# A change to a kernel

A Trainium2 kernel in raw Bass. Each change is traced through the code before it is run; then its result is given, and at the end why.

## The inputs

From the reference program:

~~~python
kernel_name = 'mk_seq_preln_d1_jaxref_r8_177d91'
~~~

The reference program's inputs, by name, type and shape:

~~~text
L0_attn_x: float32 [4, 1024, 128]
L0_attn_W_x: float32 [128, 96]
L0_attn_W_dt: float32 [64, 128]
L0_attn_b_dt: float32 [128]
L0_attn_A_log: float32 [128, 16]
L0_attn_D: float32 [128]
L0_attn_W_out: float32 [128, 128]
L0_attn_b_out: float32 [128]
L0_ffn_routing_W: float32 [8, 128]
L0_ffn_expert_bias: float32 [8]
L0_ffn_sW1: float32 [128, 64]
L0_ffn_sb1: float32 [64]
L0_ffn_sW2: float32 [64, 128]
L0_ffn_sb2: float32 [128]
L0_ffn_rW1: float32 [8, 128, 64]
L0_ffn_rb1: float32 [8, 64]
L0_ffn_rW2: float32 [8, 64, 128]
L0_ffn_rb2: float32 [8, 128]
~~~

## The kernel

This version passes the check below. Parts that the changes do not touch are left out, as marked.

~~~python
from contextlib import ExitStack
import concourse.bass as bass
from concourse import mybir
ALU = mybir.AluOpType
ACT = mybir.ActivationFunctionType
AX = mybir.AxisListType
F32 = mybir.dt.float32
I32 = mybir.dt.int32
BF16 = mybir.dt.bfloat16
P = 128
FREE = 1
LN_EPS = 1e-5
LOG_TINY = 27.631021115928547
UNDERFLOW = -104.0
# ... lines 15 to 24 stand in the diff
    B, L, DM = x.shape
    R = W_dt.shape[0]
    N = A_log.shape[1]
    E, _, H = rW1.shape
    T = L // P
    TT = TAIL // P
    TH = T // 2
    HT = TH * P
    TB = B * TT
    J = T // TT
    U = 2 * J
    UA = U - 2
    NB = E * H // P
    NK = NB + 1
    EB = P // H
    GR = 3 * E + 1
    KX = H + GR
    SEG = TAIL + 1
    assert DM == P and H == 64 and N == 16 and L % HT == 0 and B == 4
    offs, total = [], 0
    for _, ns, w, _ in CLASSES:
# ... lines 46 to 52 stand in the diff
            return ctx.enter_context(nc.sbuf_tensor(name, shape, dt))
        def sem(name):
            return ctx.enter_context(nc.semaphore(name))
        bank = ctx.enter_context(nc.psum_tensor("bank", [P, 8, 512], F32))
# ... lines 57 to 68 left out
        cwout = sb("cwout", [P, P])
        alog = sb("alog", [P, N])
        aneg = sb("aneg", [P, N])
        aval = sb("aval", [P, N])
        dcol = sb("dcol", [P, 1])
        bdt = sb("bdt", [P, 1])
        bout = sb("bout", [P, P])
# ... lines 76 to 84 left out
        xa = sb("xa", [P, J, B, TT, P])
        ra = sb("ra", [P, J, B, TT, P])
        tst = sb("tst", [P, TB, 6])
        tmv = sb("tmv", [P, TB, 2])
        trs = sb("trs", [P, TB])
        txn = sb("txn", [P, TB, P])
        txT = sb("txT", [P, TB, P])
# ... lines 92 to 94 left out
        tdl = sb("tdl", [P, B, SEG])
        tsu = sb("tsu", [P, B, SEG])
        tw = sb("tw", [P, B, TAIL])
        tbc = sb("tbc", [P, TB, 2 * N])
        gprod = sb("gprod", [P, N, B])
        gmax = sb("gmax", [P, 1])
        gmx1 = sb("gmx1", [1, 1])
# ... lines 102 to 107 stand in the diff
        rs1 = sb("rs1", [P, UA, TH])
        xT1 = sb("xT1", [P, 2, TH, P])
        st2 = sb("st2", [P, 2, TH, 6])
        mv2 = sb("mv2", [P, 2, TH, 2])
        rs2 = sb("rs2", [P, 2, TH])
        xn2 = sb("xn2", [P, 2, TH, P])
# ... lines 114 to 148 left out
        gmv = sb("gmv", [P, T, 2])
        grs = sb("grs", [P, T])
# ... lines 151 to 154 left out
        def sems(names):
            return [sem(n) for n in names.split()]
        ld_wx, ld_wout, ld_small, ld_bout, ld_ffn1, ld_ffn2, ld_rw = \
            sems("ld_wx ld_wout ld_small ld_bout ld_ffn1 ld_ffn2 ld_rw")
        ld_x = [sem(f"ld_x{j}") for j in range(J)]
        stored = sems("stored0 stored1")
        zeroed, consts, consts2, picked, wxT_t, wxT_c, wcomb_p, wcomb_c, rwT_p, rwT_c, dwout_c, avg_p, cwout_c = \
            sems("zeroed consts consts2 picked wxT_t wxT_c wcomb_p wcomb_c rwT_p rwT_c dwout_c avg_p cwout_c")
# ... lines 163 to 170 stand in the diff
        g_zero, g_su, g_w, g_col, g_BC, g_a, g_s, g_v, g_h, g_hs, g_zc, g_y, g_o, g_res, g_yT = \
            sems("g_zero g_su g_w g_col g_BC g_a g_s g_v g_h g_hs g_zc g_y g_o g_res g_yT")
        s_st, s_mv, s_ve, s_rs, s_o, s_x1 = sems("s_st s_mv s_ve s_rs s_o s_x1")
        n_st, n_mv, n_ve, n_rs, n_xn = sems("n_st n_mv n_ve n_rs n_xn")
        turned, turn_read = sems("turned turn_read")
        r_p, r_lg, r_ab, r_ex, r_ln, r_pos, r_u, r_u1, r_rc, r_l1, r_q, r_tq, r_spq, r_sp, r_lnsp, r_act = \
            sems("r_p r_lg r_ab r_ex r_ln r_pos r_u r_u1 r_rc r_l1 r_q r_tq r_spq r_sp r_lnsp r_act")
# ... lines 178 to 180 left out
        f_up, f_silu, f_gT, f_cf, f_g, f_dn, f_out = sems("f_up f_silu f_gT f_cf f_g f_dn f_out")
# ... lines 182 to 185 left out
        GENERAL = 1
# ... lines 187 to 190 left out
        def past(eng, semaphore, count):
            if not (isinstance(count, int) and count <= 0):
                eng.wait_ge(semaphore, count)
# ... lines 194 to 196 left out
        def unit(t, u):
            h = B // 2 * (u % 2)
            return t[:, u // 2, h:h + B // 2, :, :].rearrange("p b s d -> p (b s) d")
# ... lines 200 to 211 stand in the diff
            _, ns, w, _ = CLASSES[c]
            return t[:, offs[c]:offs[c] + ns * B * w]
        def wide(t, c):
            _, ns, w, _ = CLASSES[c]
            return flat(t, c).rearrange("p (n b w) -> p n b w", n=ns, b=B)
        def chunk(t, c, i):
            v = flat(t, c)
            return v[:, ROWS * i:min(ROWS * (i + 1), v.shape[1])]
        yT = wide(fv, 0)[:, 0]
        banks = bank[:, :, :].rearrange("p k n -> p (k n)")
        def psum_class(c):
            _, ns, w, first = CLASSES[c]
# ... lines 224 to 227 left out
        def _(sp):
# ... lines 229 to 261 left out
        def _(pool):
# ... lines 263 to 269 left out
            pool.memset(logt[:, :], LOG_TINY).then_inc(consts, 1)
            pool.memset(mask[:, :], 1.0).then_inc(zeroed, 1)
            pool.memset(tdl[:, :, TAIL:SEG], 0.0).then_inc(consts, 1)
            pool.wait_ge(zeroed, 2)
            pool.memset(mask[:, TAIL::SEG], 0.0).then_inc(consts, 1)
            def inv_sqrt(rs, mv, n, mv_ready, sum_ready, ready, u):
                pool.wait_ge(mv_ready, u + 1)
# ... lines 277 to 327 stand in the diff
            for e in range(E):
                pool.memset(ramp[:, e:e + 1], float(E - e)).then_inc(consts2, 1)
            pool.wait_ge(zeroed, 4)
            pool.affine_select(out=identb[:, :], in_=identb[:, :], compare_op=ALU.not_equal, fill=1.0,
                               base=0, pattern=[[-1, P]], channel_multiplier=1).then_inc(consts2, 1)
            for i in range(3):
                if i:
                    pool.wait_ge(picked, i)
# ... lines 336 to 345 stand in the diff
                pool.tensor_scalar(lgr[:, :, :], lg[:, :, :], 0.0, None, ALU.max).then_inc(r_pos, 1)
                pool.wait_ge(r_ex, v)
                pool.tensor_scalar(lgu[:, :, :], lge[:, :, :], 1.0, -1.0, ALU.add, ALU.add).then_inc(r_u, 1)
                pool.wait_ge(r_u, v)
                pool.tensor_scalar(lgu[:, :, :], lgu[:, :, :], TINY, None, ALU.max).then_inc(r_u1, 1)
                pool.wait_ge(r_ln, v)
                pool.tensor_scalar(lgq[:, :, :], lga[:, :, :], TINY, None, ALU.add).then_inc(r_l1, 1)
                pool.wait_ge(r_rc, v)
                pool.wait_ge(r_l1, v)
                pool.tensor_tensor(lgq[:, :, :], lgq[:, :, :], lgu[:, :, :], ALU.mult).then_inc(r_q, 1)
                pool.wait_ge(r_q, v)
                pool.tensor_tensor(lgq[:, :, :], lgq[:, :, :], lge[:, :, :], ALU.mult).then_inc(r_tq, 1)
                pool.wait_ge(r_tq, v)
                pool.wait_ge(r_pos, v)
                pool.tensor_tensor(lgq[:, :, :], lgq[:, :, :], lgr[:, :, :], ALU.add).then_inc(r_spq, 1)
                pool.wait_ge(r_spq, v)
                pool.tensor_scalar(lsp[:, :, :], lgq[:, :, :], LEAST, None, ALU.max).then_inc(r_sp, 1)
            sums = [0]
            def add(dst, a, b):
                pool.tensor_tensor(dst, a, b, ALU.add).then_inc(t_sum, 1)
                sums[0] += 1
# ... lines 367 to 402 stand in the diff
            pool.sem_inc(t_yall, 1)
            norm2(6)
            norm2(7)
            softplus(3)
        @block.scalar
        def _(act):
# ... lines 409 to 426 left out
            def evac1(u):
                past(act, s_o, u - 1)
                turn_out("first", u, xT1[:, u % 2, :, :].rearrange("p t q -> p (t q)"))
# ... lines 430 to 457 left out
            logarithm(0)
            logarithm(1)
# ... lines 460 to 465 stand in the diff
                    act.wait_ge(multiplied, 1 + sum(q[1] >= MANY for q in CLASSES[:c]))
                    op = act.activation(flat(dst, c), flat(dst, c), func, **bias)
                else:
                    for n in range(ns):
                        op = act.activation(wide(dst, c)[:, n], src, func,
                                            scale=aval[:, k0 + n:k0 + n + 1], **bias)
                op.then_inc(ready, 1)
            act.wait_ge(t_dl, 2)
# ... lines 474 to 482 stand in the diff
                    act.wait_ge(g_tp, b + 1)
                    act.copy(gxT[:, :, :].rearrange("p t q -> p (t q)"), two(0)).then_inc(g_xT, 1)
# ... lines 485 to 494 left out
                    with act.Fori(0, N) as n:
                        i = N * b + n
                        act.wait_ge(g_col, 3 * i + 3)
                        act.wait_ge(g_h, i + FREE)
                        act.activation(gd[:, :], gdl[:, 0:L], ACT.Exp, scale=gan[:, :]).then_inc(g_a, 1)
                        act.wait_ge(g_hs, i + FREE)
# ... lines 501 to 517 stand in the diff
                act.wait_ge(r_lg, v)
                act.activation(lga[:, :, :], lg[:, :, :], ACT.Abs).then_inc(r_ab, 1)
# ... lines 520 to 523 left out
            def roots(j):
                v = j + 1
                act.wait_ge(r_sp, v)
                act.activation(lga[:, :, :], lsp[:, :, :], ACT.Ln).then_inc(r_lnsp, 1)
                act.wait_ge(r_lnsp, v)
                act.activation(gact[:, :, :], lga[:, :, :], ACT.Exp, scale=0.5).then_inc(r_act, 1)
                act.preload_act_table_set("silu_and_others")
# ... lines 531 to 536 left out
            def silu(u, k):
                act.wait_ge(f_up, NK * u + k + 1)
                src = bank[:, 2 + (NK * u + k) % 2, :]
                if k < NB:
                    past(act, f_g, NB * (u - 1) + k + 1)
                    act.activation(hs[:, k, :], src, ACT.Silu, bias=b1[:, k:k + 1]).then_inc(f_silu, 1)
                else:
                    past(act, f_dn, u - 1)
# ... lines 545 to 568 stand in the diff
        def _(pe):
            pe.wait_ge(consts, 2)
            pe.wait_ge(ld_wx, 32)
            pe.transpose(bank[0:R, 7, 0:P], wx[:, 0:R], ident[:, :]).then_inc(wxT_t, 1)
            pe.wait_ge(wxT_c, 1)
            pe.matmul(bank[:, 2, 0:P], wxT[:, :], wdt[:, :], start=True, stop=True).then_inc(wcomb_p, 1)
            pe.wait_ge(dwout_c, 1)
            pe.matmul(bank[:, 4, 0:P], average[:, :], dwout[:, :], start=True, stop=True).then_inc(avg_p, 1)
            def turn(kind, u, tile, ready, count):
                pe.wait_ge(ready, count)
                past(pe, turn_read, turn_no(kind, u) - 1)
                for t in range(TH):
                    mm = pe.transpose(bank[:, 0, P * t:P * t + P], tile(t), ident[:, :])
                mm.then_inc(turned, 1)
            def turn1(u):
                turn("first", u, lambda t: unit(xa, u)[:, t, :], ld_x[u // 2], 16 * B)
            def turn2(u):
                turn("second", u, lambda t: xn2[:, u % 2, t, :], n_xn, u + 1)
            def turn_gates(u):
                pe.wait_ge(r_cf, u // 2 + 1)
                pe.wait_ge(turn_read, turn_no("gates", u) - 1)
                for t in range(TH):
                    mm = pe.matmul(bank[0:GR, 0, P * t:P * t + P], g3[:, u // 2 % 2, TH * (u % 2) + t, :],
                                   identb[:, :], start=True, stop=True)
                mm.then_inc(turned, 1)
# ... lines 594 to 607 stand in the diff
                        q = TH * (u - UA) + t
                        pe.matmul(dst, txT[:, q, :], dwout[:, :], start=True, stop=False)
                        mm = pe.matmul(dst, yT[:, q // TT, P * (q % TT):P * (q % TT) + P], wout[:, :],
                                       start=False, stop=True)
                mm.then_inc(s_o, 1)
            for k in range(2):
                for j in range(TB // 2):
                    q = TB // 2 * k + j
                    pe.wait_ge(t_xn, q + 1)
                    mm = pe.transpose(bank[:, 5 + k, P * j:P * j + P], txn[:, q, :], ident[:, :])
                mm.then_inc(t_tp, 1)
            turn1(0)
            pe.wait_ge(wcomb_c, 1)
            for k in range(2):
                pe.wait_ge(t_xT, k + 1)
                pe.matmul(bank[:, 2 + k, :], wcomb[:, :],
# ... lines 624 to 639 stand in the diff
                pe.wait_ge(turn_read, 4)
                pe.wait_ge(s_x1, 2)
                pe.wait_ge(t_bc, 1)
                with pe.Fori(0, B) as b:
                    pe.wait_ge(g_xn, b + 1)
                    for t in range(T):
                        mm = pe.transpose(banks[:, P * t:P * t + P], gxn[:, t, :], ident[:, :])
                    mm.then_inc(g_tp, 1)
                    pe.wait_ge(g_xT, b + 1)
                    for k in range(2):
                        mm = pe.matmul(bank[:, 2 + k, :], wcomb[:, :],
# ... lines 651 to 653 left out
                    for t in range(T):
                        mm = pe.matmul(bank[:, 4, 2 * N * t:2 * N * (t + 1)], gxT[:, t, :],
# ... lines 656 to 658 left out
                    with pe.Fori(0, N) as n:
# ... lines 660 to 662 left out
                        for s in range(2):
                            for t in range(T):
                                mm = pe.transpose(banks[:, 1024 * (1 + s) + P * t:1024 * (1 + s) + P * t + P],
# ... lines 666 to 668 left out
                    for t in range(T):
                        mm = pe.matmul(banks[:, 3072 + P * t:3072 + P * t + P], gy[:, t, :], wout[:, :],
# ... lines 671 to 673 left out
            def spread(c, column, dst, first, last):
                k0, ns, w, _ = CLASSES[c]
                rows = min(w, P)
                lo = P - rows
                for at in range(first, last, rows):
                    n, b, s = at // w // B, at // w % B, at % w // P
                    src = tbc[lo:P, TT * b + TT - max(1, w // P) + s, column + k0 + n:column + k0 + n + 1]
                    mm = pe.transpose(dst[:, at - first:at - first + rows], src.to_broadcast([rows, P]),
                                      ident[lo:P, lo:P])
                return mm
# ... lines 684 to 693 stand in the diff
                past(pe, r_lg, u // 2)
                at = TH * E * (u % 2)
                for t in range(TH):
                    mm = pe.matmul(bank[:, 7, at + E * t:at + E * t + E], xT2[:, u % 4, P * t:P * t + P],
                                   rwT[:, :], start=True, stop=True)
                mm.then_inc(r_p, 1)
            def up(u, k):
                j = NK * u + k
                m = P if k < NB else H
                past(pe, f_silu, j - 1)
                pe.matmul(bank[0:m, 2 + j % 2, :], w1[:, P * k:P * k + m], xT2[:, u % 4, :],
                          start=True, stop=True).then_inc(f_up, 1)
            def gates_up(u, k):
                j = NB * u + k
                if k == 0:
                    pe.wait_ge(f_gT, u + 1)
                past(pe, f_g, j - 1)
# ... lines 711 to 789 stand in the diff
                dve.sem_inc(used, FREE)
            dve.wait_ge(ld_x[J - 1], 16 * B)
            for b in range(B):
                for s in range(TT):
                    q = TT * b + s
                    dve.bn_stats(tst[:, q, :], xa[:, J - 1, b, s, :]).then_inc(t_st, 1)
            for q in range(TB):
# ... lines 797 to 809 left out
            def stats1(u):
                dve.wait_ge(ld_x[u // 2], 16 * B)
                moments(u, xa, st1, mv1, u, s_st, s_mv)
            def stats2(u):
                moments(u, ra, st2, mv2, u % 2, n_st, n_mv)
            def scale2(u):
                if u >= 2:
                    dve.wait_ge(turned, turn_no("second", u - 2))
                dve.wait_ge(n_rs, u + 1)
                for t in range(TH):
                    q = dve.tensor_scalar(xn2[:, u % 2, t, :], unit(ra, u)[:, t, :], mv2[:, u % 2, t, 0:1],
                                          rs2[:, u % 2, t:t + 1], ALU.subtract, ALU.mult)
                q.then_inc(n_xn, 1)
            dve.wait_ge(t_rs, 1)
            for q in range(TB):
                dve.tensor_scalar(txn[:, q, :], xa[:, J - 1, q // TT, q % TT, :], tmv[:, q, 0:1],
                                  trs[:, q:q + 1], ALU.subtract, ALU.mult).then_inc(t_xn, 1)
            dve.wait_ge(avg_p, 1)
            dve.wait_ge(dwout_c, 1)
# ... lines 829 to 834 stand in the diff
                else:
                    dve.wait_ge(t_ab, 1)
# ... lines 837 to 842 stand in the diff
                seqs = slice(B // 2 * k, B // 2 * (k + 1))
                dve.wait_ge(t_ln, k + 1)
                dve.tensor_tensor(tdl[:, seqs, 0:TAIL], tre[:, seqs, :], tab[:, seqs, :], ALU.add)\
                   .then_inc(t_dl, 1)
                dve.wait_ge(t_dl, k + 1)
                backwards = slice(B // 2 * SEG - 1, None, -1)
                dve.tensor_tensor_scan(tsu[:, seqs, :].rearrange("p b w -> p (b w)")[:, backwards],
# ... lines 850 to 854 left out
            for c, (k0, ns, w, _) in enumerate(CLASSES):
                gp = dve.tensor_tensor(gprod[:, k0:k0 + ns, :],
                                       aval[:, k0:k0 + ns].unsqueeze(2).to_broadcast([P, ns, B]),
                                       tsu[:, :, TAIL - w].unsqueeze(1).to_broadcast([P, ns, B]), ALU.mult)
            gp.then_inc(t_gp, 1)
            dve.wait_ge(t_gp, 1)
            dve.tensor_reduce(gmax[:, :], gprod[:, :, :].rearrange("p n b -> p (n b)"), AX.X, ALU.max)\
               .then_inc(t_gm, 1)
            dve.wait_ge(t_gt, 1)
# ... lines 864 to 884 stand in the diff
                for j in range(J):
                    dve.wait_ge(ld_x[j], 16 * B)
                dve.wait_ge(res_init, UA)
                dve.memset(gdl[:, L:L + 1], 0.0).then_inc(g_zero, 1)
                with dve.Fori(0, B) as b:
                    for t in range(T):
                        dve.bn_stats(gst[:, t, :], xa[:, t // TT, b, t % TT, :]).then_inc(g_st, 1)
# ... lines 892 to 942 left out
            def scan_inputs(c):
                _, ns, w, _ = CLASSES[c]
                dve.wait_ge(t_w, 1)
                dve.wait_ge(t_B, c + 1)
                dve.tensor_tensor(wide(fv, c), psum_class(c).rearrange("p (n b w) -> p n b w", n=ns, b=B),
                                  tw[:, :, TAIL - w:TAIL].unsqueeze(1).to_broadcast([P, ns, B, w]),
                                  ALU.mult).then_inc(t_v, 1)
            def scan(c):
                dve.wait_ge(t_v, c + 1)
# ... lines 952 to 963 stand in the diff
                dve.tensor_tensor(dst[:, :, :], a, b, op).then_inc(ready, 1)
                dve.wait_ge(ready, v)
            def most(dst, src, ready, v):
                dve.tensor_reduce(dst[:, :], src[:, :, :], AX.X, ALU.max).then_inc(ready, 1)
                dve.wait_ge(ready, v)
            def choose(j):
# ... lines 970 to 991 left out
            def settle(j):
                v = j + 1
                dve.wait_ge(r_act, v)
                small(ALU.mult, gval, oh1[:, :, :], gact[:, :, :], r_val, v)
                if j >= 2:
                    dve.wait_ge(turned, turn_no("gates", 2 * j - 3))
                part = [g3[:, j % 2, :, E * i:E * (i + 1)] for i in range(3)]
                dve.tensor_copy(part[0], gval[:, :, :]).then_inc(r_hi, 1)
                dve.wait_ge(r_hi, v)
                small(ALU.subtract, grest, gval[:, :, :], part[0], r_rem, v)
                dve.tensor_copy(part[1], grest[:, :, :]).then_inc(r_mid, 1)
                dve.wait_ge(r_mid, v)
                dve.tensor_tensor(part[2], grest[:, :, :], part[1], ALU.subtract).then_inc(r_cf, 1)
            def gate(u, k):
                j = NB * u + k
                past(dve, f_dn, u - 1)
                dve.wait_ge(f_cf, j + 1)
                dve.wait_ge(f_silu, NK * u + k + 1)
                dve.tensor_tensor(gt[:, u % 2, k, :], hs[:, k, :], bank[:, 4 + j % 2, :], ALU.mult)\
                   .then_inc(f_g, 1)
            def residual2(u):
                dve.wait_ge(f_dn, u + 1)
                past(dve, stored[u % 2], 16 * B // 2 * (u // 2))
                dve.tensor_tensor(yo[:, u % 2, :, :], unit(ra, u),
                                  bank[:, 6, :].rearrange("p (t q) -> p t q", t=TH), ALU.add)\
                   .then_inc(f_out, 1)
            stats2(0)
            stats2(1)
            scan_inputs(0)
            scale2(0)
# ... lines 1022 to 1065 stand in the diff
_INS = ['L0_attn_x', 'L0_attn_W_x', 'L0_attn_W_dt', 'L0_attn_b_dt', 'L0_attn_A_log', 'L0_attn_D',
        'L0_attn_W_out', 'L0_attn_b_out', 'L0_ffn_routing_W', 'L0_ffn_expert_bias', 'L0_ffn_sW1',
        'L0_ffn_sb1', 'L0_ffn_sW2', 'L0_ffn_sb2', 'L0_ffn_rW1', 'L0_ffn_rb1', 'L0_ffn_rW2', 'L0_ffn_rb2']
def kernel(**inputs):
# ... lines 1070 to 1079 left out
    shape = arrays["in_L0_attn_x"].shape
# ... lines 1081 to 1084 left out
~~~

## The check

Each version is built for the chip and then run in the instruction-level simulator with its race detector on. The run must end, and the outputs must be finite and agree with the reference within bounds. A version can fail by a data race, a semaphore race, a deadlock, NaN or inf, wrong values, a read of memory that it has not written, or a refusal by the build. The simulator fills memory that was never written with NaN and refuses most reads of bytes that still belong to an earlier tile.

## Change 1, to the kernel above

~~~diff
--- before.py
+++ after.py
@@ -15,10 +15,9 @@
 TAKEN = -1e30
 TINY = 1e-30
 LEAST = 1e-18
-CLASSES = [(0, 1, 256, 2), (1, 2, 128, 4), (3, 4, 64, 2), (7, 8, 32, 4), (15, 1, 32, 6)]
+CLASSES = [(0, 1, 256, 2), (1, 2, 128, 4), (3, 4, 64, 4), (7, 8, 32, 4), (15, 1, 32, 4)]
 TAIL = 256
 ROWS = 512
-C_CHUNKS = [2, 2, 3, 2]
 MANY = 8
 def build(nc, x, W_x, W_dt, b_dt, A_log, D, W_out, b_out, routing_W, expert_bias,
           sW1, sb1, sW2, sb2, rW1, rb1, rW2, rb2, out):
@@ -46,7 +45,7 @@
         offs.append(total)
         total += ns * B * w
     CHUNKS = [(c, i) for c, (_, ns, w, _) in enumerate(CLASSES) for i in range(-(-ns * B * w // ROWS))]
-    assert sum(C_CHUNKS) == len(CHUNKS) and 2 * len(C_CHUNKS) == U
+    assert len(CHUNKS) == 9 and U == 8
     ctx = ExitStack()
     with ctx:
         def sb(name, shape, dt=F32):
@@ -102,6 +101,7 @@
         flag = sb("flag", [1, 1], I32)
         fa = sb("fa", [P, total])
         fs = sb("fs", [P, total])
+        cs = sb("cs", [P, 2, ROWS])
         fv = sb("fv", [P, total])
         st1 = sb("st1", [P, UA, TH, 6])
         mv1 = sb("mv1", [P, UA, TH, 2])
@@ -163,8 +163,8 @@
         aneg_c, aval_c, res_init = sems("aneg_c aval_c res_init")
         t_st, t_mv, t_ve, t_rs, t_xn, t_tp, t_xT, t_z, t_ab, t_ex, t_re, t_ln, t_dl, t_su, t_w = \
             sems("t_st t_mv t_ve t_rs t_xn t_tp t_xT t_z t_ab t_ex t_re t_ln t_dl t_su t_w")
-        t_bcp, t_bc, t_gp, t_gm, t_gt, t_g1, t_flag, t_B, t_C, t_v, t_pa, t_ps, t_a, t_a0, t_s, t_h, t_hs = \
-            sems("t_bcp t_bc t_gp t_gm t_gt t_g1 t_flag t_B t_C t_v t_pa t_ps t_a t_a0 t_s t_h t_hs")
+        t_bcp, t_bc, t_gp, t_gm, t_gt, t_g1, t_flag, t_B, t_C, t_v, t_pa, t_ps, t_a, t_a0, t_s, t_h, t_cs, t_cw = \
+            sems("t_bcp t_bc t_gp t_gm t_gt t_g1 t_flag t_B t_C t_v t_pa t_ps t_a t_a0 t_s t_h t_cs t_cw")
         t_zc, t_sum, t_yall = sems("t_zc t_sum t_yall")
         g_st, g_mv, g_ve, g_rs, g_xn, g_tp, g_xT, g_z, g_bcp, g_bc, g_ab, g_ex, g_re, g_ln, g_dl = \
             sems("g_st g_mv g_ve g_rs g_xn g_tp g_xT g_z g_bcp g_bc g_ab g_ex g_re g_ln g_dl")
@@ -200,12 +200,14 @@
         def seq(v):
             return v.rearrange("p j s d -> p (j s) d")
         TURNS = [("first", 0), ("first", 1), ("first", 2), ("first", 3), ("second", 0), ("second", 1),
-                 ("first", 4), ("first", 5), ("gates", 0)]
+                 ("first", 4), ("gates", 0), ("first", 5)]
         for u in range(U):
             if u % 2 and u + 1 < U:
                 TURNS += [("second", u + 1), ("second", u + 2)]
             if u + 1 < U:
                 TURNS += [("gates", u + 1)]
+        def out_bank(u):
+            return 6 if u == 1 else 1
         def turn_no(kind, u):
             return TURNS.index((kind, u)) + 1
         def flat(t, c):
@@ -277,51 +279,6 @@
                 pool.tensor_tensor(rs, mv, epsv[:, 0:n], ALU.add).then_inc(sum_ready, 1)
                 pool.wait_ge(sum_ready, u + 1)
                 pool.tensor_tensor(rs, rs, mhalf[:, 0:n], ALU.pow).then_inc(ready, 1)
-            pool.wait_ge(consts, 4)
-            inv_sqrt(trs[:, :], tmv[:, :, 1], TB, t_mv, t_ve, t_rs, 0)
-            def norm1(u):
-                inv_sqrt(rs1[:, u, :], mv1[:, u, :, 1], TH, s_mv, s_ve, s_rs, u)
-            def norm2(u):
-                inv_sqrt(rs2[:, u % 2, :], mv2[:, u % 2, :, 1], TH, n_mv, n_ve, n_rs, u)
-            def with_bias(u):
-                pool.wait_ge(ld_x[u // 2], 16 * B)
-                pool.tensor_tensor(unit(ra, u), unit(xa, u),
-                                   bout[:, :].unsqueeze(1).to_broadcast([P, TH, P]),
-                                   ALU.add).then_inc(res_init, 1)
-            norm1(0)
-            pool.wait_ge(ld_bout, 16)
-            for u in range(4):
-                with_bias(u)
-            norm1(1)
-            pool.wait_ge(t_dl, 2)
-            pool.wait_ge(t_xT, 2)
-            pool.tensor_tensor(tw[:, :, :], tdl[:, :, 0:TAIL],
-                               txT[:, :, :].rearrange("p (b s) q -> p b (s q)", b=B),
-                               ALU.mult).then_inc(t_w, 1)
-            def times_A(dst, src, c, ready):
-                k0, ns, w, _ = CLASSES[c]
-                pool.tensor_tensor(wide(dst, c), src.unsqueeze(1).to_broadcast([P, ns, B, w]),
-                                   aval[:, k0:k0 + ns].unsqueeze(2).unsqueeze(3).to_broadcast([P, ns, B, w]),
-                                   ALU.mult).then_inc(ready, 1)
-            pool.wait_ge(aval_c, 1)
-            many = [c for c in range(len(CLASSES)) if CLASSES[c][1] >= MANY]
-            for c in many:
-                times_A(fa, tdl[:, :, TAIL - CLASSES[c][2]:TAIL], c, t_pa)
-            pool.wait_ge(t_su, 2)
-            for c in many:
-                times_A(fs, tsu[:, :, SEG - CLASSES[c][2]:SEG], c, t_ps)
-            for u in range(4, UA):
-                with_bias(u)
-            pool.wait_ge(t_flag, 1)
-            with pool.If(pool.value_load(flag[0:1, 0:1], min_val=0, max_val=1) == GENERAL):
-                with pool.Fori(0, B) as b:
-                    inv_sqrt(grs[:, :], gmv[:, :, 1], T, g_mv, g_ve, g_rs, b)
-                pool.wait_ge(g_res, 2 * B)
-            norm2(0)
-            norm2(1)
-            for c, (_, ns, w, _) in enumerate(CLASSES):
-                pool.wait_ge(t_a, c + 1)
-                pool.memset(flat(fa, c)[:, 0::w], 0.0).then_inc(t_a0, 1)
             pool.memset(identb[:, :], 0.0).then_inc(zeroed, 1)
             pool.memset(pick[:, :, :], 0.0).then_inc(zeroed, 1)
             pool.memset(g3[:, :, :, GR - 1:GR], 1.0).then_inc(consts2, 1)
@@ -336,10 +293,66 @@
                 pool.affine_select(out=pick[:, :, :], in_=pick[:, :, :], compare_op=ALU.not_equal, fill=1.0,
                                    base=-E * i, pattern=[[-1, E], [0, H]], channel_multiplier=1)\
                     .then_inc(picked, 1)
+            pool.wait_ge(consts, 4)
+            inv_sqrt(trs[:, :], tmv[:, :, 1], TB, t_mv, t_ve, t_rs, 0)
+            def norm1(u):
+                inv_sqrt(rs1[:, u, :], mv1[:, u, :, 1], TH, s_mv, s_ve, s_rs, u)
+            def norm2(u):
+                inv_sqrt(rs2[:, u % 2, :], mv2[:, u % 2, :, 1], TH, n_mv, n_ve, n_rs, u)
+            def with_bias(u):
+                pool.wait_ge(ld_x[u // 2], 16 * B)
+                pool.tensor_tensor(unit(ra, u), unit(xa, u),
+                                   bout[:, :].unsqueeze(1).to_broadcast([P, TH, P]),
+                                   ALU.add).then_inc(res_init, 1)
+            pool.wait_ge(ld_bout, 16)
+            with_bias(0)
+            with_bias(1)
+            norm1(0)
+            norm1(1)
+            with_bias(2)
+            with_bias(3)
+            with_bias(4)
+            norm1(2)
+            with_bias(5)
+            def times_A(dst, src, c, ready):
+                k0, ns, w, _ = CLASSES[c]
+                pool.tensor_tensor(wide(dst, c), src.unsqueeze(1).to_broadcast([P, ns, B, w]),
+                                   aval[:, k0:k0 + ns].unsqueeze(2).unsqueeze(3).to_broadcast([P, ns, B, w]),
+                                   ALU.mult).then_inc(ready, 1)
+            pool.wait_ge(t_dl, 2)
+            pool.wait_ge(aval_c, 1)
+            many = [c for c in range(len(CLASSES)) if CLASSES[c][1] >= MANY]
+            for c in many:
+                times_A(fa, tdl[:, :, TAIL - CLASSES[c][2]:TAIL], c, t_pa)
+            pool.wait_ge(t_su, 2)
+            for c in many:
+                times_A(fs, tsu[:, :, SEG - CLASSES[c][2]:SEG], c, t_ps)
+            pool.wait_ge(t_dl, 2)
+            pool.wait_ge(t_xT, 2)
+            pool.tensor_tensor(tw[:, :, :], tdl[:, :, 0:TAIL],
+                               txT[:, :, :].rearrange("p (b s) q -> p b (s q)", b=B),
+                               ALU.mult).then_inc(t_w, 1)
+            pool.wait_ge(t_flag, 1)
+            with pool.If(pool.value_load(flag[0:1, 0:1], min_val=0, max_val=1) == GENERAL):
+                with pool.Fori(0, B) as b:
+                    inv_sqrt(grs[:, :], gmv[:, :, 1], T, g_mv, g_ve, g_rs, b)
+                pool.wait_ge(g_res, 2 * B)
+            norm1(3)
+            norm2(0)
+            norm2(1)
+            for c, (_, ns, w, _) in enumerate(CLASSES):
+                pool.wait_ge(t_a, c + 1)
+                pool.memset(flat(fa, c)[:, 0::w], 0.0).then_inc(t_a0, 1)
+            def weight_C(q):
+                c, i = CHUNKS[q]
+                pool.wait_ge(t_s, c + 1)
+                pool.wait_ge(t_cs, q + 1)
+                v = chunk(fs, c, i)
+                pool.tensor_tensor(v, v, cs[:, q % 2, 0:v.shape[1]], ALU.mult).then_inc(t_cw, 1)
             def weigh(c):
                 pool.wait_ge(t_h, c + 1)
-                pool.wait_ge(t_s, c + 1)
-                pool.tensor_tensor(flat(fa, c), flat(fv, c), flat(fs, c), ALU.mult).then_inc(t_hs, 1)
+                pool.wait_ge(t_cw, sum(q <= c for q, _ in CHUNKS))
+                pool.tensor_tensor(flat(fv, c), flat(fv, c), flat(fs, c), ALU.mult).then_inc(t_zc, 1)
             def softplus(j):
                 v = j + 1
                 pool.wait_ge(r_lg, v)
@@ -367,36 +380,39 @@
                 pool.wait_ge(t_sum, sums[0])
             def sum_class(c):
                 _, ns, w, _ = CLASSES[c]
-                pool.wait_ge(t_zc, sum(q <= c for q, _ in CHUNKS))
+                pool.wait_ge(t_zc, c + 1)
                 v = wide(fv, c)
                 n = ns
                 while n > 1:
                     n //= 2
                     add(v[:, 0:n], v[:, 0:n], v[:, n:2 * n])
                 add(yT[:, :, TAIL - w:TAIL], yT[:, :, TAIL - w:TAIL], v[:, 0])
-            norm1(2)
-            norm1(3)
+            weight_C(0)
+            weight_C(1)
+            softplus(0)
+            for q in range(2, 6):
+                weight_C(q)
+            norm2(2)
+            norm2(3)
+            for q in range(6, len(CHUNKS)):
+                weight_C(q)
             weigh(0)
-            softplus(0)
+            softplus(1)
             norm1(4)
             norm1(5)
             weigh(1)
-            norm2(2)
-            norm2(3)
-            weigh(2)
-            softplus(1)
-            weigh(3)
-            weigh(4)
-            pool.wait_ge(t_zc, sum(c == 0 for c, _ in CHUNKS))
             sum_class(1)
             norm2(4)
             norm2(5)
             with_bias(6)
             with_bias(7)
+            weigh(2)
             sum_class(2)
+            weigh(3)
+            sum_class(3)
+            weigh(4)
+            sum_class(4)
             softplus(2)
-            sum_class(3)
-            sum_class(4)
             with pool.If(pool.value_load(flag[0:1, 0:1], min_val=0, max_val=1) == GENERAL):
                 pool.tensor_copy(yT, gtail[:, :, :]).then_inc(g_yT, 1)
                 stop_for(pool, g_yT, 1)
@@ -460,6 +476,7 @@
             act.wait_ge(t_bcp, 1)
             act.copy(tbc[:, :, :].rearrange("p t n -> p (t n)"), bank[:, 4, 0:TB * 2 * N]).then_inc(t_bc, 1)
             evac1(1)
+            evac1(2)
             def per_state(c, dst, src, func, multiplied, ready, **bias):
                 k0, ns, w, _ = CLASSES[c]
                 if ns >= MANY:
@@ -474,9 +491,8 @@
             act.wait_ge(aval_c, 1)
             for c, (_, _, w, _) in enumerate(CLASSES):
                 per_state(c, fa, tdl[:, :, TAIL - w:TAIL], ACT.Exp, t_pa, t_a)
-                if c == 0:
-                    evac1(2)
-            evac1(3)
+                if c == 1:
+                    evac1(3)
             act.wait_ge(t_flag, 1)
             with act.If(act.value_load(flag[0:1, 0:1], min_val=0, max_val=1) == GENERAL):
                 with act.Fori(0, B) as b:
@@ -501,17 +517,25 @@
                         act.activation(gs[:, :], gsu[:, 1:L + 1], ACT.Sigmoid, scale=gan[:, :],
                                        bias=logt[:, :]).then_inc(g_s, 1)
                 act.wait_ge(g_res, 2 * B)
+            def C_out(q):
+                act.wait_ge(t_C, q + 1)
+                past(act, t_cw, q - 1)
+                n = chunk(fs, *CHUNKS[q]).shape[1]
+                act.copy(cs[:, q % 2, 0:n], bank[:, 6, 0:n]).then_inc(t_cs, 1)
             act.wait_ge(t_su, 2)
             act.wait_ge(consts, 5)
             for c, (_, _, w, _) in enumerate(CLASSES):
                 per_state(c, fs, tsu[:, :, SEG - w:SEG], ACT.Sigmoid, t_ps, t_s, bias=logt[:, :])
-                if c == 1:
+                if c == 0:
                     act.wait_ge(rwT_p, 1)
                     act.copy(rwT[:, :], bank[:, 7, 0:E]).then_inc(rwT_c, 1)
+                if c == 1:
+                    C_out(0)
                 if c == 2:
                     evac2(0)
                 if c == 3:
                     evac2(1)
+            C_out(1)
             def exponents(j):
                 v = j + 1
                 act.preload_act_table_set("natural_log_exp_and_others")
@@ -545,24 +569,30 @@
                     act.activation(gt[0:H, u % 2, k, :], src[0:H, :], ACT.Silu,
                                    bias=b1[0:H, k:k + 1]).then_inc(f_silu, 1)
             exponents(0)
+            roots(0)
+            C_out(2)
             evac1(4)
-            roots(0)
-            evac1(5)
+            C_out(3)
             gates_out(0)
+            C_out(4)
             act.wait_ge(ld_ffn1, 16 * (NB + 3))
             for u in range(U):
                 ahead = u % 2 and u + 1 < U
+                silu(u, 0)
                 if ahead:
                     evac2(u + 1)
-                silu(u, 0)
+                silu(u, 1)
                 if ahead:
                     evac2(u + 2)
-                silu(u, 1)
-                if ahead:
                     exponents((u + 1) // 2)
                     roots((u + 1) // 2)
                 for k in range(2, NK):
+                    if u == 0:
+                        C_out(3 + k)
                     silu(u, k)
+                if u == 0:
+                    C_out(8)
+                    evac1(5)
                 if u + 1 < U:
                     gates_out(u + 1)
         @block.tensor
@@ -594,14 +624,12 @@
             def attn_out(u):
                 if u < UA:
                     pe.wait_ge(turn_read, turn_no("first", u))
+                else:
+                    pe.wait_ge(t_yall, 1)
+                if u != 1:
                     past(pe, s_x1, u)
-                elif u == UA:
-                    pe.wait_ge(t_yall, 1)
-                    pe.wait_ge(t_zc, len(CHUNKS))
-                else:
-                    pe.wait_ge(s_x1, u)
                 for t in range(TH):
-                    dst = bank[:, 1, P * t:P * t + P]
+                    dst = bank[:, out_bank(u), P * t:P * t + P]
                     if u < UA:
                         mm = pe.matmul(dst, xT1[:, u % 2, t, :], cwout[:, :], start=True, stop=True)
                     else:
@@ -624,16 +652,16 @@
                           txT[:, TB // 2 * k:TB // 2 * (k + 1), :].rearrange("p t q -> p (t q)"),
                           start=True, stop=True).then_inc(t_z, 1)
             pe.wait_ge(cwout_c, 1)
+            attn_out(0)
             for q in range(TB):
                 mm = pe.matmul(bank[:, 4, 2 * N * q:2 * N * (q + 1)], txT[:, q, :], wx[:, R:R + 2 * N],
                                start=True, stop=True)
             mm.then_inc(t_bcp, 1)
             turn1(1)
-            attn_out(0)
+            attn_out(1)
             turn1(2)
             pe.wait_ge(t_gm, 1)
             pe.transpose(bank[0:1, 7, 0:P], gmax[:, :], ident[:, :]).then_inc(t_gt, 1)
-            attn_out(1)
             turn1(3)
             pe.wait_ge(t_flag, 1)
             with pe.If(pe.value_load(flag[0:1, 0:1], min_val=0, max_val=1) == GENERAL):
@@ -684,10 +712,10 @@
             def spread_C(q):
                 c, i = CHUNKS[q]
                 if q:
-                    pe.wait_ge(t_zc, q)
+                    pe.wait_ge(t_cs, q)
                 else:
-                    pe.wait_ge(s_x1, UA)
-                spread(c, N, bank[:, 1, :], ROWS * i, min(ROWS * (i + 1), CLASSES[c][1] * B * CLASSES[c][2]))\
+                    pe.wait_ge(s_x1, 2)
+                spread(c, N, bank[:, 6, :], ROWS * i, min(ROWS * (i + 1), CLASSES[c][1] * B * CLASSES[c][2]))\
                     .then_inc(t_C, 1)
             def router(u):
                 pe.wait_ge(turn_read, turn_no("second", u))
@@ -711,79 +739,89 @@
                 pe.matmul(bank[:, 4 + j % 2, :],
                           pick[:, EB * k:EB * (k + 1), :].rearrange("p e h -> p (e h)"),
                           gT[:, u % 2, :], start=True, stop=True).then_inc(f_cf, 1)
-            def down(u, tiles_of):
-                if 0 in tiles_of:
-                    pe.wait_ge(f_g, NB * (u + 1))
-                    pe.wait_ge(f_silu, NK * (u + 1))
-                    pe.wait_ge(turn_read, turn_no("gates", u))
-                    past(pe, f_out, u)
-                for t in tiles_of:
+            def down(u):
+                pe.wait_ge(f_g, NB * (u + 1))
+                pe.wait_ge(f_silu, NK * (u + 1))
+                pe.wait_ge(turn_read, turn_no("gates", u))
+                past(pe, f_out, u)
+                for t in range(TH):
                     for k in range(NK):
                         rows = P if k < NB else KX
                         mm = pe.matmul(bank[:, 6, P * t:P * t + P], gt[0:rows, u % 2, k, P * t:P * t + P],
                                        w2[0:rows, k, :], start=(k == 0), stop=(k == NK - 1))
-                if TH - 1 in tiles_of:
-                    mm.then_inc(f_dn, 1)
+                mm.then_inc(f_dn, 1)
             pe.wait_ge(ld_rw, 32)
             pe.transpose(bank[:, 7, 0:E], rw[:, :], ident[0:E, 0:E]).then_inc(rwT_p, 1)
             pe.wait_ge(t_bc, 1)
-            for c, (_, ns, w, first) in enumerate(CLASSES):
-                if c in (2, 3):
-                    pe.wait_ge(t_v, c - 1)
+            def spread_B(c):
+                _, ns, w, first = CLASSES[c]
+                if c >= 2:
+                    pe.wait_ge(t_v, c)
                 spread(c, 0, banks[:, ROWS * first:], 0, ns * B * w).then_inc(t_B, 1)
-                if c == 1:
-                    turn2(0)
-                    turn2(1)
+            spread_B(0)
+            spread_B(1)
+            spread_C(0)
+            turn2(0)
+            turn2(1)
             pe.wait_ge(rwT_c, 1)
             router(0)
             router(1)
+            spread_C(1)
+            spread_B(2)
+            pe.wait_ge(ld_ffn1, 16 * (NB + 3))
+            pe.wait_ge(t_v, 1)
+            up(0, 0)
+            up(0, 1)
+            spread_C(2)
             attn_out(2)
+            spread_B(3)
             turn1(4)
-            attn_out(3)
-            turn1(5)
-            attn_out(4)
-            attn_out(5)
-            pe.wait_ge(ld_ffn1, 16 * (NB + 3))
+            spread_C(3)
+            pe.wait_ge(consts2, 2 + E)
+            spread_B(4)
+            turn_gates(0)
+            spread_C(4)
             pe.wait_ge(ld_ffn2, 16 * (NB + 5))
+            pe.wait_ge(picked, 3)
             pe.wait_ge(t_v, len(CLASSES))
-            pe.wait_ge(consts2, 2 + E)
-            turn_gates(0)
-            pe.wait_ge(picked, 3)
-            done = 0
             for u in range(U):
                 ahead = u % 2 and u + 1 < U
-                chunks = C_CHUNKS[u] if u < len(C_CHUNKS) else 0
+                if u == UA - 2:
+                    attn_out(UA)
+                if u:
+                    up(u, 0)
                 if ahead:
                     turn2(u + 1)
-                if chunks > 0:
-                    spread_C(done)
-                if u == UA - 2:
-                    attn_out(UA)
-                up(u, 0)
+                if u:
+                    up(u, 1)
                 if ahead:
                     turn2(u + 2)
-                up(u, 1)
+                if u == 1:
+                    attn_out(4)
                 if ahead:
                     router(u + 1)
                     router(u + 2)
-                if chunks > 1:
-                    spread_C(done + 1)
+                if u == 2:
+                    attn_out(5)
                 if u == UA - 2:
                     attn_out(UA + 1)
+                if u == 1:
+                    pe.wait_ge(t_cs, len(CHUNKS))
                 if u:
-                    down(u - 1, range(TH // 2))
-                if chunks > 2:
-                    spread_C(done + 2)
-                if u:
-                    down(u - 1, range(TH // 2, TH))
-                done += chunks
+                    down(u - 1)
                 for k in range(NB):
                     gates_up(u, k)
                     if k + 2 < NK:
                         up(u, k + 2)
+                    if u == 0:
+                        spread_C(5 + k)
+                        if k == 1:
+                            attn_out(3)
+                if u == 0:
+                    turn1(5)
                 if u + 1 < U:
                     turn_gates(u + 1)
-            down(U - 1, range(TH))
+            down(U - 1)
         @block.vector
         def _(dve):
             for used in (g_h, g_hs, g_zc):
@@ -829,6 +867,21 @@
             dve.tensor_tensor(cwout[:, :], dwout[:, :], bank[:, 4, 0:P], ALU.subtract).then_inc(cwout_c, 1)
             for u in range(4):
                 stats1(u)
+            def residual1(u):
+                dve.wait_ge(s_o, u + 1)
+                dve.wait_ge(res_init, u + 1)
+                r = unit(ra, u)
+                if u < UA:
+                    dve.wait_ge(s_rs, u + 1)
+                    for t in range(TH):
+                        q = dve.scalar_tensor_tensor(out=r[:, t, :],
+                                                     in0=bank[:, out_bank(u), P * t:P * t + P],
+                                                     scalar=rs1[:, u, t:t + 1], in1=r[:, t, :],
+                                                     op0=ALU.mult, op1=ALU.add)
+                else:
+                    q = dve.tensor_tensor(r, r, bank[:, 1, :].rearrange("p (t q) -> p t q", t=TH), ALU.add)
+                q.then_inc(s_x1, 1)
+                dve.wait_ge(s_x1, u + 1)
             for k in (1, 0):
                 if k:
                     dve.wait_ge(t_z, 2)
@@ -837,6 +890,7 @@
                 dve.wait_ge(ld_small, 32)
                 dve.tensor_scalar(tre[:, B // 2 * k:B // 2 * (k + 1), :].rearrange("p b w -> p (b w)"),
                                   bank[:, 2 + k, :], bdt[:, :], 0.0, ALU.add, ALU.max).then_inc(t_re, 1)
+            residual1(0)
             dve.wait_ge(t_re, 2)
             dve.wait_ge(consts, 7)
             for k in range(2):
@@ -864,21 +918,6 @@
             dve.tensor_reduce(gmx1[:, :], bank[0:1, 7, 0:P], AX.X, ALU.max).then_inc(t_g1, 1)
             dve.wait_ge(t_g1, 1)
             dve.tensor_scalar(flag[:, :], gmx1[:, :], UNDERFLOW, None, ALU.is_ge).then_inc(t_flag, 1)
-            def residual1(u):
-                dve.wait_ge(s_o, u + 1)
-                dve.wait_ge(res_init, u + 1)
-                r = unit(ra, u)
-                if u < UA:
-                    dve.wait_ge(s_rs, u + 1)
-                    for t in range(TH):
-                        q = dve.scalar_tensor_tensor(out=r[:, t, :], in0=bank[:, 1, P * t:P * t + P],
-                                                     scalar=rs1[:, u, t:t + 1], in1=r[:, t, :],
-                                                     op0=ALU.mult, op1=ALU.add)
-                else:
-                    q = dve.tensor_tensor(r, r, bank[:, 1, :].rearrange("p (t q) -> p t q", t=TH), ALU.add)
-                q.then_inc(s_x1, 1)
-                dve.wait_ge(s_x1, u + 1)
-            residual1(0)
             residual1(1)
             dve.wait_ge(t_flag, 1)
             with dve.If(dve.value_load(flag[0:1, 0:1], min_val=0, max_val=1) == GENERAL):
@@ -952,12 +991,6 @@
                 dve.wait_ge(t_a0, c + 1)
                 dve.tensor_tensor_scan(flat(fv, c), flat(fa, c), flat(fv, c), 0.0, ALU.mult, ALU.add)\
                    .then_inc(t_h, 1)
-            def times_C(q):
-                c, i = CHUNKS[q]
-                dve.wait_ge(t_C, q + 1)
-                dve.wait_ge(t_hs, c + 1)
-                v = chunk(fv, c, i)
-                dve.tensor_tensor(v, chunk(fa, c, i), bank[:, 1, 0:v.shape[1]], ALU.mult).then_inc(t_zc, 1)
             def over_experts(t):
                 return t[:, :].unsqueeze(2).to_broadcast([P, T, E])
             def small(op, dst, a, b, ready, v):
@@ -1022,44 +1055,54 @@
             scale2(1)
             scan_inputs(1)
             stats1(4)
-            stats1(5)
-            scan(0)
-            scan_inputs(2)
             dve.wait_ge(ld_rw, 32)
             dve.wait_ge(consts2, 1 + E)
             choose(0)
+            scan_inputs(2)
             residual1(2)
+            settle(0)
             scan_inputs(3)
             scan_inputs(4)
+            gate(0, 0)
+            gate(0, 1)
+            residual1(3)
+            stats2(2)
+            gate(0, 2)
+            stats2(3)
+            gate(0, 3)
+            scale2(2)
+            scale2(3)
+            stats1(5)
+            scan(0)
+            choose(1)
             scan(1)
-            settle(0)
-            residual1(3)
+            settle(1)
+            residual2(0)
+            gate(1, 0)
+            gate(1, 1)
             scan(2)
+            gate(1, 2)
+            gate(1, 3)
             residual1(4)
+            stats2(4)
+            residual1(5)
+            stats2(5)
             scan(3)
-            residual1(5)
+            scale2(4)
+            scale2(5)
             scan(4)
-            done = 0
-            for u in range(U):
-                chunks = C_CHUNKS[u] if u < len(C_CHUNKS) else 0
-                ahead = u % 2 and u + 1 < U
-                if ahead:
+            for u in range(2, U):
+                if u % 2 and u + 1 < U:
                     choose((u + 1) // 2)
-                for q in range(done, done + chunks):
-                    times_C(q)
-                done += chunks
-                if ahead:
                     settle((u + 1) // 2)
                 if u == UA - 2:
                     residual1(UA)
+                    stats2(UA)
                     residual1(UA + 1)
-                if u % 2 == 0 and u + 2 < U:
-                    stats2(u + 2)
-                    stats2(u + 3)
-                    scale2(u + 2)
-                    scale2(u + 3)
-                if u:
-                    residual2(u - 1)
+                    stats2(UA + 1)
+                    scale2(UA)
+                    scale2(UA + 1)
+                residual2(u - 1)
                 for k in range(NB):
                     gate(u, k)
             residual2(U - 1)
~~~

### Trace

1. Hunks in order.
 - `CLASSES`: class 2 goes to first bank 4 and class 4 to first bank 4; `C_CHUNKS` goes.
 - The assert asks for 9 chunks and U == 8.
 - New `cs` [P, 2, 512], 4096 bytes per partition.
 - `t_hs` goes; `t_cs` and `t_cw` come.
 - `TURNS`: gates 0 before first 5. `out_bank(u)`: 6 for u = 1, else 1.
 - Pool: constants moved first, biases/norms/`times_A` reordered, `weight_C` new, `weigh` writes `fv` and raises `t_zc`, `sum_class` waits `c + 1`.
 - Act: `evac1` moved, `C_out` copies bank 6 to `cs`, FFN loop reordered.
 - PE: `attn_out` waits changed, C spreads into bank 6, B spreads interleaved, `down` whole.
 - DVE: `residual1` moved up, `times_C` gone, schedule unrolled for u = 0, 1.

2. Sizes. The class sizes are 1024, 1024, 1024, 1024, 128. Chunks are 2+2+2+2+1 = 9, indices 0,1 / 2,3 / 4,5 / 6,7 / 8. With H = 64 and NB = 4 (as `spread_C(5 + k)` needs for chunks 5..8), NK = 5. Act calls `C_out` 0, 1, 2, 3, 4, then 5, 6, 7 at k = 2..4, then 8. PE and pool use the same order. The growth of 4 KiB cannot be totalled, as many allocations are left out.

3. Could two B classes meet in banks 4 and 5? Classes 1, 2 and 3 fill both, class 4 takes 128 columns of bank 4. `pe.wait_ge(t_v, c)` gives 2, 3, 4 for c = 2, 3, 4, each the count of reads through the previous class. Class 0 sits in banks 2 and 3; `up(0, 0)` follows `t_v >= 1`. `gates_up(0, 0)` on bank 4 follows `t_v >= 5`. `psum_class` takes the same `first`. The bank 4 projection is read before `t_bc`. Closed.

4. Bank 6. The `txn` transposes with k = 1 used it; PE passes `t_xT >= 2` before `attn_out(1)`. `residual1(1)` reads it through the same `out_bank(u)`, and `spread_C(0)` waits `s_x1 >= 2`. Chunk q waits `t_cs >= q`, raised by act's copy of q-1. `down(0)` follows `pe.wait_ge(t_cs, len(CHUNKS))`, that is 9. Each of these writers and readers of the bank is thus ordered, so no collision among them.

5. Bank 1. `attn_out(2)` waits `s_x1` 2, then 3, 4, 5 for u = 3..5, and 6, 7 for the last two. `attn_out(1)` needs none, since it writes bank 6. `xT1` slots: `evac1(2)` needs `s_o >= 1`, `evac1(3)` 2, `evac1(4)` 3, `evac1(5)` 4, each the matmul that last read the slot.

6. `cs`. `C_out(q)` waits `t_cw >= q - 1`, which is completion of chunk q-2 in the same slot. `weight_C(q)` waits `t_cs >= q + 1` and `t_s >= c + 1`. For q = 8, width 128 is written and 128 read. GpSimd cannot reach PSUM (the Trainium skill's PSUM page); its operands here are `fs` and `cs`, both SBUF. Legal.

7. Data for y. `weigh(c)` waits `t_h >= c + 1` and `t_cw` 2, 4, 6, 8, 9, then writes `fv`, the scan's output, after the scan finished. `sum_class(c)` waits `t_zc >= c + 1`. For c = 1 that also covers class 0, which holds `yT`. Product h·s·C is unchanged, only regrouped. PE's removed `t_zc` wait before `attn_out(UA)` is covered by `t_yall`, incremented after every sum's `t_sum` wait.

8. Turn order. PE: first 0–3, second 0, 1, first 4, gates 0, first 5, gates 1, second 2, 3, gates 2. Act evacuates in that order: `evac1(4)`, `gates_out(0)`, `evac1(5)` after `C_out(8)`, `gates_out(1)`, `evac2(2)`, `evac2(3)`. `TURNS` has the same sequence (first 5 is number 9, gates 1 number 10).

9. Deadlock before the branch? DVE's `residual1(0)` needs `s_o` 1, `res_init` 1, `s_rs` 1. Pool reaches `norm1(0)` after only loads and `t_mv`. PE's `attn_out(0)` needs `cwout_c`, made before it, and `evac1(0)`; that call is in left-out lines before the logarithms, while both `t_re` precede `residual1(0)`. `evac1(3)` needs `turn1(3)`, after `t_gm`, which does not use `fa`. Of the general branch's needs, `turn_read` 4, `s_x1` 2 and `res_init` 6 are all issued earlier.

10. After the branch, first trips. Act's `C_out(0)` follows PE's `spread_C(0)`, which waits only `s_x1` 2. PE's `spread_C(1)` follows the routers; they need `rwT_c` and evac2(0), (1), all before `C_out(1)`. Pool then does `weight_C(0)`, `(1)`, `softplus(0)`; DVE's `choose(0)` may wait on pool there, and pool waits on nothing of DVE later than `choose(0)`. `roots(0)` then frees `settle(0)`. `scan_inputs(3)` needs `spread_B(3)`, which waits `t_v >= 3`, given before `settle(0)`. `spread_B(4)` waits 4, then `turn_gates(0)` has `r_cf` 1.

11. Middle trip, u = 0. `C_out(5)` needs `spread_C(5)`, after `gates_up(0, 0)` and `up(0, 2)` with `f_silu >= 1`; satisfied. `attn_out(3)` needs `s_x1` 3, from `residual1(2)`. `C_out(8)` needs `t_cw >= 7`, so pool must pass `norm2(3)`, so DVE `stats2(3)`, after `gate(0, 2)`. That needs `f_cf` 3 and `f_silu` 3: `gates_up(0, 2)` waits `f_g >= 1` and `silu(0, 2)` follows `C_out(5)`. No cycle.

12. u = 1 and 2. `softplus(1)` follows `weigh(0)`, needing `t_h` 1; DVE puts `scan(0)` before `choose(1)`. `residual1(4)` needs `norm1(4)`, after `softplus(1)`, and `attn_out(4)`, issued before the routers. `residual1(5)` needs `attn_out(5)`, issued at u = 2 before `down(1)`. Before it stand `up(2, 1)` with `f_silu >= 10` and `turn_gates(2)` with `r_cf` 2, both available. `scale2(4)` needs `norm2(4)`, after `weigh(1)` with `t_h` 2; met by `scan(1)`.

13. Tail. `weigh(4)` needs `scan(4)`, and `norm2(5)` comes before it, with `stats2(5)` already done. `choose(2)` at u = 3 meets `softplus(2)`; at u = 4 `attn_out(UA)` waits `t_yall`. `residual1(6)`, `stats2(6)`, `residual1(7)`, `stats2(7)` precede `scale2(6)`, matching pool's `norm2(6)`, `norm2(7)`. `ra` 6, 7 have bias with `res_init` 8.

14. Moved constants: `zeroed` reaches 2 then 4 on pool alone, and `consts2`, `picked` keep their counts. `rs2` reuse: `norm2(2)` waits `n_mv` 3, raised after `scale2(0)` on DVE, whose queue is strict FIFO by the Trainium skill's tensor engine page.

15. Weighing: no fault found in printed lines. The riskiest access is bank 6 shared by `attn_out(1)`, C chunks and `down`, closed by `s_x1` 2, `t_cs` q and `t_cs` 9. Remaining risk lies in the unseen bodies and the space total. The forecast is a pass.

Verdict before the run: it passes the check (chance of passing: 85 in 100).

### Result

The version passed the check.

## Why change 1 passed

A near version failed with a data race:

~~~text
RaceCondition: Single-core race (core 0)
READ(cwout) without proper synchronization with prior op WRITE(cwout) which is DVE instruction #26, but this READ is only synchronized with DVE instructions through #25.
Prior Instruction I-1727 : DVE TensorTensor wait:S[dwout_c]>=1 out=[dt.float32@cwout_set:[[128, 128], [1, 128]]] in=[dt.float32@dwout_set:[[128, 128], [1, 128]], dt.float32@bank_set+2048:[[4096, 128], [1, 128]]] op=AluOpType.subtract  update:S[cwout_c]++1
[cut]
~~~

From that version to this one:

~~~diff
--- before.py
+++ after.py
@@ -652,6 +652,6 @@
                           txT[:, TB // 2 * k:TB // 2 * (k + 1), :].rearrange("p t q -> p (t q)"),
                           start=True, stop=True).then_inc(t_z, 1)
+            pe.wait_ge(cwout_c, 1)
             attn_out(0)
-            pe.wait_ge(cwout_c, 1)
             for q in range(TB):
                 mm = pe.matmul(bank[:, 4, 2 * N * q:2 * N * (q + 1)], txT[:, q, :], wx[:, R:R + 2 * N],
~~~

The change puts `attn_out(0)` earlier on PE, before the bank 4 B/C projection and `turn1(1)`. Its matmul takes `cwout[:, :]` as its moving operand, and DVE writes that buffer in `dve.tensor_tensor(cwout[:, :], dwout[:, :], bank[:, 4, 0:P], ALU.subtract).then_inc(cwout_c, 1)`. The waits inside `attn_out(0)` are `turn_read` only, since `past(pe, s_x1, 0)` emits nothing. That covers `xT1`, not `cwout`. The printed line `pe.wait_ge(cwout_c, 1)`, directly before `attn_out(0)`, supplies the missing order.

The near version has these two lines swapped. Its message names the pair: READ(cwout) against the DVE TensorTensor, instruction #26, that updates `S[cwout_c]++1`, while the read is synchronized only through #25. So the earlier PE waits on DVE's work, `t_xn` among them, stop short of this instruction. In both versions the wait still precedes the `bank[:, 4, ...]` projection, so it also keeps DVE's read of bank 4 ahead of that overwrite.

The deciding rule, from the message, is that a cross-engine read must be synchronized with the writing engine's instructions through the write itself, not only through an earlier instruction of the same engine. The overview skill page agrees that engines synchronize only through semaphores.

On a chip. No chip run of this version is shown, and a pass in the simulator leaves that open.

The trace in hindsight. The forecast was right. The pass rests on steps 3 to 8 for banks, slots and turn order, and steps 9 to 13 for progress. The place where the near version broke is touched only in step 9, "`attn_out(0)` needs `cwout_c`, made before it", as part of a deadlock check; no step tests the position of the wait against the `cwout` read.

Step 9 is false in "after only loads and `t_mv`": before `norm1(0)` Pool also passes waits on `zeroed` (1, 2 and 4), `picked`, `consts` 4 and `t_ve` 1.

Step 9 places `evac1(0)` in left-out lines, and step 14 counts `zeroed` partly from left-out lines. The passing run settles the open space total and shows no deadlock in the simulated run.

To carry over. When a matmul is moved earlier on its queue, list every operand, constant weights included, and check that a wait that covers that operand's producing instruction still stands ahead of it.
